# A change to a kernel

A Trainium2 kernel in raw Bass. Each change is traced through the code before it is run; then its result is given, and at the end why.

## The inputs

From the reference program:

~~~python
kernel_name = 'mk_cond_resid_d4_seqx_r2_c4d35f'
~~~

The reference program's inputs, by name, type and shape:

~~~text
x: float32 [16, 512, 512]
cond_1024: float32 [16, 512]
L0_cond_W1: float32 [512, 512]
L0_cond_b1: float32 [512]
L0_cond_W2: float32 [512, 512]
L0_cond_b2: float32 [512]
L1_cond_Wx: float32 [512, 512]
L1_cond_Wh: float32 [512, 512]
L1_cond_b: float32 [512]
L2_cond_W_f: float32 [512, 512]
L2_cond_b_f: float32 [512]
L2_cond_W_i: float32 [512, 512]
L2_cond_b_i: float32 [512]
L2_cond_W_h: float32 [512, 512]
L2_cond_b_h: float32 [512]
L3_cond_base_layer: float32 [512, 512]
L3_cond_w1: float32 [512, 512]
L3_cond_b1: float32 [512]
L3_cond_w2: float32 [512, 8192]
L3_cond_b2: float32 [8192]
L3_cond_ln_g: float32 [512]
L3_cond_ln_b: float32 [512]
~~~

## The kernel

This version passes the check below. Parts that the changes do not touch are left out, as marked.

~~~python
from contextlib import ExitStack
import concourse.bass as bass
from concourse import mybir
P = 128
B, T, D = 16, 512, 512
C = D // P
TS = 32
NBLK = T // TS
TOK = B * TS
RANK = 8
PADB = 32
EPS2 = 1e-8
# ... lines 13 to 19 left out
QUOTA = 6
# ... lines 21 to 23 left out
LAST_GROUPS = [("f", 0), ("i", 0), ("c", 0), ("f", 1), ("i", 1), ("c", 1), ("f", 2), ("i", 2), ("f", 3), ("i", 3), ("c", 2), ("c", 3)]
# ... lines 25 to 49 left out
def build(nc, x, cond, W1, b1, W2, b2, Wx, Wh, bx, Wf, bf, Wi, bi, Wc, bc, base, w1, c1, w2, c2, ln_g, ln_b, out):
    with ExitStack() as keep:
        def sb(name, shape, dt=F32):
            return keep.enter_context(nc.sbuf_tensor(name, shape, dt))
        ident = sb("ident", [P, P])
        condT = sb("condT", [P, C, PADB])
        x2_d, g_d, n_d = (nc.dram_tensor(s, [B, P, C, T], F32, kind="Internal").ap() for s in ("x2_d", "g_d", "n_d"))
        xa_d = nc.dram_tensor("xa_d", [RANK, B, D], F32, kind="Internal").ap()
        xb_d = nc.dram_tensor("xb_d", [B, 2 * RANK, D], F32, kind="Internal").ap()
        xnat = sb("xnat", [P, C, D])
        xnew = sb("xnew", [P, C, TOK])
        xt0 = sb("xt0", [P, C, TOK])
        xw = [sb(f"xw{q}", [P, TS, C, B]) for q in range(2)]
        hbuf = sb("hbuf", [P, TS, C, B])
        wx_hi, wx_lo = sb("wx_hi", [P, C, D], F32R), sb("wx_lo", [P, C, D], F32R)
# ... lines 65 to 73 stand in the diff
def by_chunk(steps):
    return steps[:].rearrange("p t c b -> p (t c b)").rearrange("p (c d) -> p c d", c=C)
def recurrence(nc, v):
# ... lines 77 to 82 stand in the diff
            return ctx.enter_context(nc.sbuf_tensor(name, shape, dt))
        def ps(name, shape):
            return ctx.enter_context(nc.psum_tensor(name, shape, F32))
        def sem(name):
            return ctx.enter_context(nc.semaphore(name))
        split = {k: (sb(f"{k}_hi", [P, C, D], F32R), sb(f"{k}_lo", [P, C, D], F32R)) for k in "fic"}
        split["x"] = v["wx_hi"], v["wx_lo"]
        wh_hi, wh_lo = (b[:].bitcast(F16).rearrange("p e (f d) -> p (e f) d", d=D) for b in (Sb, Pb))
        whs = sb("whs", [P, 4])
        sbx = sb("sbx", [P, C])
# ... lines 93 to 95 left out
        xt = [v["xt0"], U0]
        with ExitStack() as late:
            g_last, n_last = (late.enter_context(nc.sbuf_tensor(s, [P, C, TOK], F32)) for s in ("g_last", "n_last"))
        x1hi, x1lo = sb("x1hi", [P, C, TOK], F32R), sb("x1lo", [P, C, TOK], F32R)
        with ExitStack() as early:
            stage = [early.enter_context(nc.sbuf_tensor(f"stage{e}", [P, C, D], F32)) for e in range(2)]
# ... lines 102 to 119 left out
        raw = {"1": by_chunk(hbuf), "2": by_chunk(xw[1]), "f": stage[0][:], "i": stage[1][:],
               "c": gates[:, 0:C]}
        wT1, wT2, wx, wh, w1h = xt[1][:], gn[:], xt[0][:], gates[:, 0:C], by_chunk(xw[1])
# ... lines 123 to 125 left out
        crow, cent, ae = sb("crow", [B, D]), sb("cent", [B, D]), sb("ae", [B, D])
        lng, lnb = sb("lng", [B, D]), sb("lnb", [B, D])
        row = sb("row", [1, 3, D])
        ones = sb("ones", [1, PADB])
        stat = sb("stat", [B, 4])
        aeT = sb("aeT", [P, C, PADB])
        sg, hg, zs = (sb(s, [P, P]) for s in ("sg", "hg", "zs"))
        hT, hgT = sb("hT", [P, C, PADB]), sb("hgT", [P, C, PADB])
        (d_cond, d_w1, d_w2, d_wx, d_wh, d_f, d_i, d_c, d_rows, d_ln, d_h1, d_bias, d_c2) = (
            sem("p_" + s) for s in "d_cond d_w1 d_w2 d_wx d_wh d_f d_i d_c d_rows d_ln d_h1 d_bias d_c2".split())
        d_ring, d_lr = [sem(f"p_d_ring{e}") for e in range(3)], [sem(f"p_d_lr{e}") for e in range(2)]
        (s_id, s_one, s_pad, s_cols, s_colsT, s_wt, s_w1T, s_w1Tv, s_w2T, s_w2Tv, s_z, s_zc, s_v, s_sg, s_turn, s_turned, s_ln, s_ae,
         s_mx, s_amx, s_wh, s_wxh, s_wxl, s_wt3, s_w3h, s_w3l, s_hyp, s_lr) = (
# ... lines 139 to 147 stand in the diff
         s_gs, s_r, s_fr, s_in, s_g, s_n, s_h0) = (
            sem("r_" + s) for s in ("s_tr s_x1 s_x1h s_x1l s_mv s_xp s_xw s_rec s_pre0 s_pre s_h s_hs s_x2 s_x2h s_x2l s_f s_i s_c s_fs s_is "
                                    "s_gs s_r s_fr s_in s_g s_n s_h0").split())
        UP = C
        def cnt(j, per, pos):
            i, q = j
            return i * (2 * per) + (q * per + pos)
        def nxt(j):
            return (j[0], 1) if j[1] == 0 else (j[0] + 1, 0)
        def prv(j):
            return (j[0], 0) if j[1] == 1 else (j[0] - 1, 1)
        FIRST, LAST = (0, 0), (NBLK // 2 - 1, 1)
        def first(j, n=0):
            return isinstance(j[0], int) and 2 * j[0] + j[1] == n
        block = ctx.enter_context(nc.Block())
        @block.sync
        def _(sp):
            def load_x(t0):
                for a in range(C):
                    sp.dma_start(xnat[:, a, :], x[a * P // TS:(a + 1) * P // TS, bass.ds(t0, TS), :]).then_inc(d_x, 16)
            def spill(dst, src, b, m, done):
                sp.dma_start(dst[:, :, m, bass.ds(b[0] * (2 * TS) + b[1] * TS, TS)].rearrange("b p t -> p b t"),
                             src.rearrange("p (b t) -> p b t", t=TS)).then_inc(done, 16)
            def spill_x2(b):
                sp.wait_ge(s_x2, cnt(b, C, C))
                for m in range(C):
                    spill(x2_d, xt[b[1]][:, m, :], b, m, d_x2)
            def spill_gn(b, m):
                sp.wait_ge(s_g, cnt(b, C, UP + m + 1))
                spill(g_d, gst[:, m % 2, :], b, m, d_g[m % 2])
                sp.wait_ge(s_n, cnt(b, C, UP + m + 1))
                spill(n_d, nst[:, m % 2, :], b, m, d_n[m % 2])
# ... lines 180 to 189 left out
            def weight(dst, src, done):
                sp.dma_start(dst, src.rearrange("(c p) d -> p c d", p=P)).then_inc(done, 16)
            def as_row(src):
                return src.rearrange("(a d) -> a d", a=1)
            def unit(u):
# ... lines 195 to 199 left out
                sp.dma_start(ring[u % 3], v["w2"][k * P:(k + 1) * P, g * C * D:(g + 1) * C * D]).then_inc(d_ring[u % 3], 16)
            def factors_out(g):
                sp.wait_ge(s_lr, g + 1)
                for e in range(C):
                    src, d0 = lr[g % 2][e * PADB:e * PADB + B], (g % 2 * C + e) * (D // RANK)
                    if g < 2:
                        sp.dma_start(xa_d[:, :, d0:d0 + D // RANK].rearrange("r b d -> b r d"), src).then_inc(d_lr[g % 2], 16)
                    else:
                        for copy in range(2):
                            sp.dma_start(xb_d[:, copy * RANK:(copy + 1) * RANK, d0:d0 + D // RANK], src).then_inc(d_lr[g % 2], 16)
            sp.dma_start(crow[:], v["cond"]).then_inc(d_cond, 16)
            weight(raw["1"], v["W1"], d_w1)
            weight(raw["2"], v["W2"], d_w2)
            for n, k in enumerate(("b1", "b2", "c1")):
                sp.dma_start(row[:, n, :], as_row(v[k])).then_inc(d_rows, 16)
            weight(wx, v["Wx"], d_wx)
            for dst, k in ((lng, "ln_g"), (lnb, "ln_b")):
                sp.dma_start(dst[:], as_row(v[k]).to_broadcast([B, D])).then_inc(d_ln, 16)
            load_x(0)
            weight(wh, v["Wh"], d_wh)
            sp.dma_start(sbx[:], v["bx"].rearrange("(c p) -> p c", p=P), allow_slow_non_contiguous=True).then_inc(d_bias, 16)
            sp.wait_ge(s_wt, 2 * C)
            weight(w1h, v["w1"], d_h1)
            weight(raw["f"], v["Wf"], d_f)
            weight(raw["i"], v["Wi"], d_i)
            sp.wait_ge(s_tr, C)
            load_x(TS)
            sp.wait_ge(s_wh, 8)
            sp.wait_ge(s_z, 3)
            weight(raw["c"], v["Wc"], d_c)
            for k, w in (("f", "bf"), ("i", "bi"), ("c", "bc")):
                sp.dma_start(bias[k][:], v[w].rearrange("(c p) -> p c", p=P), allow_slow_non_contiguous=True).then_inc(d_bias, 16)
            for g in range(C):
                for e in range(C):
                    q = g * C + e
                    sp.dma_start(c2s[e * PADB:(e + 1) * PADB, g, :],
                                 as_row(v["c2"][q * D:(q + 1) * D]).to_broadcast([PADB, D])).then_inc(d_c2, 16)
            sp.wait_ge(s_tr, C * 2)
            load_x(2 * TS)
# ... lines 239 to 242 left out
            sp.wait_ge(s_tr, C * 3)
            load_x(3 * TS)
            factors_out(C - 1)
            spill_x2(FIRST)
            with sp.Fori(0, NBLK // 2 - 2) as i:
                for j, ahead in (((i, 1), 4), ((i + 1, 0), 5)):
                    middle(j, i * (2 * TS) + ahead * TS)
                    head(nxt(j))
            i = NBLK // 2 - 2
            middle((i, 1), 0)
# ... lines 253 to 272 stand in the diff
                sp.wait_ge(s_n, cnt(LAST, C, UP + m + 1))
                spill(n_d, n_last[:, m, :], LAST, m, d_last)
            sp.wait_ge(d_x, 16 * C * (NBLK + 1))
            for e in range(2):
                sp.wait_ge(d_lr[e], 16 * C * 3)
            sp.wait_ge(d_bias, 64)
        @block.tensor
        def _(pe):
            def transpose(p, m, a):
                if m == 0 and a == 0:
                    pe.wait_ge(d_x, cnt(p, 16 * C, 16 * C))
                if a == 0 and (m >= 2 or not first(p)):
                    pe.wait_ge(s_x1, cnt(p, C, m - 1))
                done = nc.tensor.transpose(trb[m % 2][:, a * P:(a + 1) * P], xnat[:, a, m * P:(m + 1) * P], ident[:])
                if a == C - 1:
                    done.then_inc(s_tr, 1)
            def step(j, t):
                pe.wait_ge(s_hs, cnt(j, TS, t + 1))
# ... lines 291 to 319 left out
            def group_mms(kind, m):
                hi, lo = split[kind]
                ahi, alo = (x1hi, x1lo) if kind == "x" else (x2hi, x2lo)
                return [(w[:, k, m * P:(m + 1) * P], a[:, k, :]) for k in range(C) for w, a in ((hi, ahi), (lo, ahi), (hi, alo))]
            def group_part(n, lo, hi, p, b):
                kind, m = GROUPS[n]
                if lo == 0:
                    if kind == "x":
                        pe.wait_ge(s_x1h, cnt(p, C, C))
                        pe.wait_ge(s_x1l, cnt(p, C, C))
                    else:
                        pe.wait_ge(s_x2h, cnt(b, C, C))
                        pe.wait_ge(s_x2l, cnt(b, C, C))
# ... lines 333 to 335 left out
                if hi == GM:
                    last.then_inc({"x": s_xp, "f": s_f, "i": s_i, "c": s_c}[kind], 1)
# ... lines 338 to 346 left out
            def factor_piece(u):
# ... lines 348 to 355 left out
                for e in range(C):
                    last = nc.tensor.matmul(lrp[g][e * PADB:(e + 1) * PADB, :], hgT[:, k, :], ring[u % 3][:, e * D:(e + 1) * D],
                                            start=(k == 0), stop=(k == C - 1), tile_position=(0, e * PADB))
                last.then_inc(s_hyp, 1)
            def first_block():
                at = 0
                for t in range(TS):
                    step(FIRST, t)
                    if t == 1:
                        pe.wait_ge(s_sg, 3)
                        nc.tensor.transpose(z, hg[:], ident[:]).then_inc(s_turn, 1)
# ... lines 367 to 373 left out
                    if t >= X_STEP and at < C * GM:
                        n, begin = at // GM, at % GM
# ... lines 376 to 381 left out
            def steps(j, lo, hi, l2=True, prep=True):
                b = prv(j) if not first(j) else None
                for t in range(lo, hi):
# ... lines 385 to 387 left out
                    at, end = t * QUOTA, (t + 1) * QUOTA
# ... lines 389 to 402 left out
            def turn_weight(src, c, dst, done):
                for r in range(C):
                    last = nc.tensor.transpose(dst[:, r * P:(r + 1) * P], src[:, r, c * P:(c + 1) * P], ident[:])
                last.then_inc(done, 1)
# ... lines 407 to 477 left out
            for n, (kind, m) in enumerate(LAST_GROUPS):
# ... lines 479 to 483 left out
                for e in range(2 * C):
                    if n == 0 and e % 2 == 0:
                        pe.wait_ge(s_x2h, cnt(LAST, C, e // 2 + 1))
                    nc.tensor.matmul(bank[n % 4][:], split[kind][e % 2][:, e // 2, m * P:(m + 1) * P], x2hi[:, e // 2, :], start=(e == 0), stop=False)
                if n == 0:
                    pe.wait_ge(s_x2l, cnt(LAST, C, C // 2))
# ... lines 490 to 494 left out
        def _(act):
# ... lines 496 to 498 left out
            def tanh(j, t):
                act.wait_ge(s_pre, cnt(j, TS, t + 1))
# ... lines 501 to 503 left out
                nc.scalar.activation(hbuf[:, t], pre[:], ACT.Tanh, scale=unscale).then_inc(s_h, 1)
            def x1_high(p, m):
                act.wait_ge(s_x1, cnt(p, C, m + 1))
                if not first(p):
                    act.wait_ge(s_xp, cnt(prv(p), C, C))
                nc.scalar.copy(x1hi[:, m, :], xnew[:, m, :]).then_inc(s_x1h, 1)
            def move(p, m):
                if not first(p) and not first(p, 1):
                    act.wait_ge(d_x2, cnt(p, 16 * C, -16 * C))
                    act.wait_ge(s_x2l, cnt(p, C, -C))
                act.wait_ge(s_x1, cnt(p, C, m + 1))
                nc.scalar.copy(xt[p[1]][:, m, :], xnew[:, m, :]).then_inc(s_mv, 1)
            def x2_high(b, m):
                act.wait_ge(s_x2, cnt(b, C, C))
                act.wait_ge(s_c, cnt(b, C, C))
                nc.scalar.copy(x2hi[:, m, :], xt[b[1]][:, m, :]).then_inc(s_x2h, 1)
            def input_products(p, m):
                act.wait_ge(s_xp, cnt(p, C, m + 1))
                nc.scalar.activation(xw[p[1]][:, :, m, :].rearrange("p t b -> p b t"), bank[m][:].rearrange("p (b t) -> p b t", t=TS),
                                     ACT.Identity, bias=sbx[:, m:m + 1], scale=whs[:, 2:3]).then_inc(s_xw, 1)
            def gate(b, kind, m, n=None):
                n = GROUPS.index((kind, m)) if n is None else n
                made, done, buf = (s_f, s_fs, fbuf) if kind == "f" else (s_i, s_is, ibuf)
                act.wait_ge(made, cnt(b, C, m + 1))
                act.wait_ge(s_g if kind == "f" else s_n, cnt(b, C, UP + m - 1))
                nc.scalar.activation(buf[:, m % 2, :], bank[n % 4][:], ACT.Sigmoid, bias=bias[kind][:, m:m + 1]).then_inc(done, 1)
            def forget_share(b, m):
                act.wait_ge(s_fr, cnt(b, C, UP + m + 1))
                if first(b, NBLK - 1):
                    dst = g_last[:, m, :]
                else:
                    act.wait_ge(d_g[m % 2], cnt(b, 16 * C // 2, 16 * (m // 2) + 16))
                    dst = gst[:, m % 2, :]
                nc.scalar.activation(dst, fbuf[:, m % 2, :], ACT.Copy, bias=EPS2).then_inc(s_g, 1)
            def weight_high(n):
                act.wait_ge(s_wt3, n + 1)
                nc.scalar.copy(split["fic"[n // C]][0][:, n % C, :], bank[n % 4][:]).then_inc(s_w3h, 1)
            def first_block():
                for t in range(TS):
# ... lines 543 to 577 left out
            for c in (0, 2):
                act.wait_ge(s_wt, c + 1)
                nc.scalar.copy(wT1[:, c, :], bank[c][:]).then_inc(s_w1T, 1)
            act.wait_ge(s_z, 1)
            nc.scalar.activation(sg[:], z, ACT.Sigmoid).then_inc(s_sg, 1)
            for c in (0, 2):
                act.wait_ge(s_wt, C + c + 1)
                nc.scalar.copy(wT2[:, c, :], bank[c][:]).then_inc(s_w2T, 1)
            act.wait_ge(d_wx, 16)
            for c in range(C):
                nc.scalar.copy(split["x"][0][:, c, :], wx[:, c, :]).then_inc(s_wxh, 1)
# ... lines 589 to 606 left out
            steps((0, 1), 0, HEAD, l2=False)
            with act.Fori(0, NBLK // 2 - 1) as i:
                sigmoid_table()
                for j in ((i, 1), (i + 1, 0)):
                    steps(j, HEAD, TS)
                    steps(nxt(j), 0, HEAD)
            sigmoid_table()
            steps(LAST, HEAD, TS, prep=False)
            for m in range(C):
                x2_high(LAST, m)
# ... lines 617 to 641 stand in the diff
                pool.wait_ge(s_x1h, cnt(p, C, m + 1))
                nc.gpsimd.tensor_tensor(x1lo[:, m, :], xnew[:, m, :], x1hi[:, m, :].bitcast(F32), ALU.subtract).then_inc(s_x1l, 1)
            def x2_low(b, m):
                pool.wait_ge(s_x2h, cnt(b, C, m + 1))
                nc.gpsimd.tensor_tensor(x2lo[:, m, :], xt[b[1]][:, m, :], x2hi[:, m, :].bitcast(F32), ALU.subtract).then_inc(s_x2l, 1)
            def add_h(j, s):
                pool.wait_ge(s_h, cnt(j, 2 * TS, 2 * STAGE * (s + 1)))
                if s == 0:
                    pool.wait_ge(s_mv, cnt(j, C, C))
                xs = xt[j[1]][:].rearrange("p c (b t) -> p c b t", t=TS)[:, :, :, s * STAGE:(s + 1) * STAGE]
                nc.gpsimd.tensor_tensor(xs, xs, hbuf[:, s * STAGE:(s + 1) * STAGE].rearrange("p t c b -> p c b t"), ALU.add).then_inc(s_x2, 1)
            def shares(b, m):
                pool.wait_ge(s_r, cnt(b, C * PIECES, PIECES * (m + 1)))
                nc.gpsimd.tensor_tensor(ibuf[:, m % 2, :], ibuf[:, m % 2, :], rbuf[:, m % 2, :], ALU.mult).then_inc(s_in, 1)
                forget_part(b, m)
            def forget_part(b, m):
                pool.wait_ge(s_r, cnt(b, C * PIECES, PIECES * (m + 1)))
                nc.gpsimd.tensor_tensor(fbuf[:, m % 2, :], fbuf[:, m % 2, :], rbuf[:, m % 2, :], ALU.mult).then_inc(s_fr, 1)
# ... lines 660 to 686 left out
            nc.gpsimd.memset(ident[:], 0.0).then_inc(s_id, 1)
            nc.gpsimd.memset(ones[:], 1.0).then_inc(s_one, 1)
            pool.wait_ge(s_id, 1)
            nc.gpsimd.affine_select(out=ident[:], in_=ident[:], compare_op=ALU.not_equal, fill=1.0, base=0,
                                    pattern=[[-1, P]], channel_multiplier=1).then_inc(s_id, 1)
            for c in range(C):
                pool.wait_ge(s_wxh, c + 1)
                nc.gpsimd.tensor_tensor(split["x"][1][:, c, :], wx[:, c, :], split["x"][0][:, c, :].bitcast(F32), ALU.subtract).then_inc(s_wxl, 1)
# ... lines 695 to 702 left out
            with pool.Fori(0, NBLK // 2 - 1) as i:
# ... lines 704 to 706 left out
            middle(LAST, prep=False)
            for m in range(C // 2):
                x2_low(LAST, m)
            shares(prv(LAST), C - 1)
            def first_u(m):
                if m == 0:
                    pool.wait_ge(d_x2, 16 * C * NBLK)
                    pool.wait_ge(s_x2h, C * NBLK)
                    pool.wait_ge(s_lowd, C // 2)
                    pool.wait_ge(s_xc, 1)
                pool.wait_ge(s_nc, m + 1)
                pool.wait_ge(s_bS, m + 1)
                nc.gpsimd.tensor_tensor(U0[:, m, :], nin[0][:, m, :], Sb[:, m % 2, :], ALU.mult).then_inc(s_bu, 1)
            def first_x(m):
# ... lines 721 to 734 stand in the diff
                first_x(m)
            pool.wait_ge(d_last, 16 * 2 * C)
        @block.vector
        def _(dve):
            def x1_gated(p, m):
                dve.wait_ge(s_tr, cnt(p, C, m + 1))
                if not first(p):
                    dve.wait_ge(s_mv, cnt(prv(p), C, m + 1))
                    dve.wait_ge(s_x1l, cnt(prv(p), C, C if first(p, 1) else m + 1))
                nc.vector.tensor_tensor(xnew[:, m, :].rearrange("p (b t) -> p b t", t=TS), trb[m % 2][:].rearrange("p (b t) -> p b t", t=TS),
                                        gate2[:, m, :].unsqueeze(2).to_broadcast([P, B, TS]), ALU.mult).then_inc(s_x1, 1)
            def gate_sum(b, m):
# ... lines 747 to 750 left out
                nc.vector.scalar_tensor_tensor(rbuf[:, m % 2, :], fbuf[:, m % 2, :], EPS2, ibuf[:, m % 2, :], ALU.add, ALU.add).then_inc(s_gs, 1)
# ... lines 752 to 756 left out
            def new_info(b, m, n=None):
                n = GROUPS.index(("c", m)) if n is None else n
                dve.wait_ge(s_c, cnt(b, C, UP + m + 1))
                dve.wait_ge(s_in, cnt(b, C, UP + m + 1))
                if first(b, NBLK - 1):
                    dst = n_last[:, m, :]
                else:
                    dve.wait_ge(d_n[m % 2], cnt(b, 16 * C // 2, 16 * (m // 2) + 16))
                    dst = nst[:, m % 2, :]
                nc.vector.scalar_tensor_tensor(dst, bank[n % 4][:], bias["c"][:, m:m + 1], ibuf[:, m % 2, :],
                                               ALU.add, ALU.mult).then_inc(s_n, 1)
            def work(j, t, item, l2, prep):
# ... lines 769 to 772 left out
                elif l2 and (t >= HEAD or not first(j)):
# ... lines 774 to 778 left out
                    else:
                        new_info(b, m)
            def weight_low(n):
                dve.wait_ge(s_w3h, n + 1)
                nc.vector.tensor_tensor(split["fic"[n // C]][1][:, n % C, :], bank[n % 4][:], split["fic"[n // C]][0][:, n % C, :].bitcast(F32),
                                        ALU.subtract).then_inc(s_w3l, 1)
            def factors(g):
                dve.wait_ge(s_hyp, C * (g + 1))
                dve.wait_ge(d_c2, 16 * C * C)
                if g >= 2:
                    dve.wait_ge(d_lr[g % 2], 16 * C)
                nc.vector.tensor_tensor(lr[g % 2], lrp[g][:].rearrange("p (d r) -> p r d", r=RANK),
                                        c2s[:, g, :].rearrange("p (d r) -> p r d", r=RANK), ALU.add).then_inc(s_lr, 1)
            def first_work(item):
# ... lines 793 to 803 left out
                else:
                    for e in range(2):
                        dve.wait_ge(d_lr[e], 16 * C * 3)
            def steps(j, lo, hi, l2=True, prep=True, early=DVE_EARLY, late=DVE_LATE, work=work):
                for t in range(lo, hi):
                    if t == 0:
                        dve.wait_ge(s_xw, cnt(j, C, C))
                    dve.wait_ge(s_rec, cnt(j, TS, t + 1))
                    nc.vector.tensor_tensor(pre0[:], rec[:, :, 0, :], xw[j[1]][:, t], ALU.add).then_inc(s_pre0, 1)
                    dve.wait_ge(s_pre0, cnt(j, TS, t + 1))
                    nc.vector.tensor_tensor(pre[:], rec[:, :, 1, :], pre0[:], ALU.add).then_inc(s_pre, 1)
                    for item in early.get(t, []):
                        work(j, t, item, l2, prep)
                    dve.wait_ge(s_h, cnt(j, 2 * TS, 2 * t + 2))
                    nc.vector.tensor_tensor(hs[:, :, 1, :], hbuf[:, t], hs[:, :, 0, :], ALU.subtract).then_inc(s_hs, 1)
# ... lines 819 to 825 left out
            for n, s in enumerate((s_c, s_fs, s_is, s_fr, s_in, s_g, s_n)):
                nc.vector.memset(pre0[:, 0, n:n + 1], 0.0).then_inc(s, UP)
            for n, s in enumerate(d_g + d_n):
                nc.vector.memset(pre0[:, 1, n:n + 1], 0.0).then_inc(s, 16)
            dve.wait_ge(d_cond, 16)
            nc.vector.tensor_reduce(stat[:, 0:1], crow[:], axis=AX.X, op=ALU.add).then_inc(s_ln, 1)
            dve.wait_ge(s_ln, 1)
            nc.vector.scalar_tensor_tensor(cent[:], stat[:, 0:1].to_broadcast([B, D]), -1.0 / D, crow[:], ALU.mult, ALU.add).then_inc(s_ln, 1)
# ... lines 834 to 837 left out
            nc.vector.tensor_scalar(stat[:, 2:3], stat[:, 1:2], 1.0 / D, LN_EPS, ALU.mult, ALU.add).then_inc(s_ln, 1)
# ... lines 839 to 844 left out
            nc.vector.tensor_tensor(hg[:], z, sg[:], ALU.mult).then_inc(s_v, 1)
# ... lines 846 to 852 left out
            nc.vector.scalar_tensor_tensor(cent[:], cent[:], stat[:, 0:1], lng[:], ALU.mult, ALU.mult).then_inc(s_ln, 1)
            dve.wait_ge(s_ln, 7)
            nc.vector.tensor_tensor(ae[:], cent[:], lnb[:], ALU.add).then_inc(s_ae, 1)
            dve.wait_ge(s_turn, 2)
            by_batch = turned.rearrange("p (c b) -> p c b", c=C)[:, :, 0:B]
            nc.vector.tensor_scalar(gate2[:], by_batch, 2.0, None, ALU.add).then_inc(s_turned, 1)
# ... lines 859 to 865 left out
            for m in range(2, C):
                dve.wait_ge(s_x1h, m + 1)
                nc.vector.tensor_tensor(x1lo[:, m, :], xnew[:, m, :], x1hi[:, m, :].bitcast(F32), ALU.subtract).then_inc(s_x1l, 1)
# ... lines 869 to 873 left out
            nc.vector.tensor_scalar(whs[:, 3:4], whs[:, 0:1], 2.0 ** -14, None, ALU.mult).then_inc(s_wh, 1)
            nc.vector.tensor_scalar(whs[:, 1:2].bitcast(I32), whs[:, 0:1].bitcast(I32), -1, 254 << 23, ALU.mult, ALU.add).then_inc(s_wh, 1)
            dve.wait_ge(s_wh, 4)
            nc.vector.tensor_scalar(whs[:, 2:3], whs[:, 1:2], 2.0 ** 14, None, ALU.mult).then_inc(s_wh, 1)
            dve.wait_ge(s_wh, 5)
            nc.vector.tensor_scalar(wh_hi, wh, whs[:, 2:3], None, ALU.mult).then_inc(s_wh, 1)
            dve.wait_ge(s_wh, 6)
            nc.vector.scalar_tensor_tensor(wh_lo, wh, whs[:, 2:3], wh_hi, ALU.mult, ALU.subtract).then_inc(s_wh, 1)
# ... lines 882 to 884 left out
            nc.vector.tensor_scalar(sbx[:], sbx[:], whs[:, 2:3], None, ALU.mult).then_inc(s_wh, 1)
            dve.wait_ge(s_turn, 3)
            nc.vector.tensor_scalar(h0wh[:], by_batch, whs[:, 2:3], None, ALU.mult).then_inc(s_turned, 1)
            dve.wait_ge(s_xw, C)
            dve.wait_ge(s_turned, 3)
            nc.vector.tensor_tensor(xw[0][:, 0], xw[0][:, 0], h0wh[:], ALU.add).then_inc(s_h0, 1)
            dve.wait_ge(s_h0, 1)
            steps(FIRST, 0, TS, early=DVE_FIRST_EARLY, late=DVE_FIRST_LATE, work=lambda j, t, item, l2, prep: first_work(item))
            steps((0, 1), 0, HEAD, early={}, late=DVE_SECOND_LATE, work=lambda j, t, item, l2, prep: first_work(item))
            with dve.Fori(0, NBLK // 2 - 1) as i:
                for j in ((i, 1), (i + 1, 0)):
                    steps(j, HEAD, TS)
                    steps(nxt(j), 0, HEAD)
            steps(LAST, HEAD, TS, prep=False)
            for m in range(C // 2, C):
                dve.wait_ge(s_x2h, cnt(LAST, C, m + 1))
                nc.vector.tensor_tensor(x2lo[:, m, :], xt[1][:, m, :], x2hi[:, m, :].bitcast(F32), ALU.subtract).then_inc(s_lowd, 1)
            for t in range(HEAD):
                for item in DVE_EARLY.get(t, []) + DVE_LATE.get(t, []):
# ... lines 904 to 915 stand in the diff
                    dve.wait_ge(s_bu, m - 1)
                nc.vector.tensor_tensor_scan(Sb[:, m % 2, ::-1], gin[0][:, m, ::-1], zero, 1.0, ALU.mult, ALU.add).then_inc(s_bS, 1)
                if m >= 2:
                    dve.wait_ge(s_bx, m - 1)
                nc.vector.tensor_tensor_scan(Pb[:, m % 2, :], gin[0][:, m, :], zero, condT[:, m, 0:1], ALU.mult, ALU.add).then_inc(s_bP, 1)
            def first_sum(m):
                dve.wait_ge(s_bu, m + 1)
                nc.vector.tensor_tensor_scan(U0[:, m, :], one, U0[:, m, :], 0.0, ALU.mult, ALU.add).then_inc(s_bH, 1)
# ... lines 924 to 959 stand in the diff
    x2_d, g_d, n_d, xa_d, xb_d, d_x2, d_last = (v[k] for k in "x2_d g_d n_d xa_d xb_d d_x2 d_last".split())
    with ExitStack() as ctx:
        def sb(name, shape, dt=F32):
            return ctx.enter_context(nc.sbuf_tensor(name, shape, dt))
        def ps(name, shape):
            return ctx.enter_context(nc.psum_tensor(name, shape, F32))
        def sem(name):
            return ctx.enter_context(nc.semaphore(name))
        NT = T // P
        PAIR = 2 * RANK
        GRP = 32
        YR = 2 * GRP + PAIR
        LOW_BY_DVE = 2
        U = [U0, sb("U1", [P, C, T])]
# ... lines 974 to 980 stand in the diff
        xbs = [sb(f"xbs{q}", [YR, D], F32R) for q in range(2)]
        ys = [sb(f"ys{q}", [YR, T], F32R) for q in range(2)]
        oout = sb("oout", [P, NT, D])
        start = sb("start", [P, 32])
# ... lines 985 to 991 stand in the diff
         s_yp, s_yh, s_yl, s_op, s_o) = (
            sem("t_" + s) for s in ("s_zero s_xat s_xah s_xal s_xag s_P s_S s_u s_xp s_H s_x3 s_x3h s_lowd s_lowp s_xbh s_xbl "
                                    "s_yp s_yh s_yl s_op s_o").split())
        def cnt(b, per, pos):
            i, q = b
            return i * (2 * per) + (q * per + pos)
        def nxt(b):
            return (b[0], 1) if b[1] == 0 else (b[0] + 1, 0)
        def number(b):
            return b[0] * 2 + b[1]
        def grp(tile, g, n=PAIR):
            return tile[g * GRP:g * GRP + n, :]
        block = ctx.enter_context(nc.Block())
        @block.sync
        def _(sp):
            streams = ((gin, g_d, d_g), (nin, n_d, d_n), (xin, x2_d, d_x))
            def load(q, b):
                for dst, src, done in streams:
                    sp.dma_start(dst[q], src[bass.ds(b, 1)].rearrange("a p c t -> (a p) c t")).then_inc(done[q], 16)
            def load_factor(q, b):
                for g in range(3):
                    sp.dma_start(grp(xbr[q], g), xb_d[bass.ds(b, 1), :, :].rearrange("a r d -> (a r) d")).then_inc(d_xb[q], 16)
            def load_ahead(b):
                sp.wait_ge(s_P, cnt(b, C, C))
                sp.wait_ge(s_S, cnt(b, C, C))
                sp.wait_ge(s_u, cnt(b, C, C))
                sp.wait_ge(s_xp, cnt(b, C, C))
                load(b[1], number(b) + 2)
                sp.wait_ge(s_xbl, cnt(b, 1, 1))
                load_factor(b[1], number(b) + 2)
            def store(b):
# ... lines 1023 to 1029 stand in the diff
            load_factor(0, 0)
            load_factor(1, 1)
            sp.wait_ge(d_last, 16 * 2 * C)
            load_ahead((0, 0))
            with sp.Fori(0, B // 2 - 2) as i:
                for q in range(2):
                    load_ahead(nxt((i, q)))
                    store((i, q))
            load_ahead((B // 2 - 2, 1))
            for q in range(2):
                store((B // 2 - 2, q))
            for q in range(2):
                store((B // 2 - 1, q))
            for t in range(NT):
                sp.wait_ge(d_out[t], 16 * (B + 1))
        @block.vector
        def _(dve):
            def scans(b, m):
                q = b[1]
                if m == 0:
                    dve.wait_ge(d_g[q], b[0] * 16 + 16)
                dve.wait_ge(s_u, cnt(b, C, m - 1))
                nc.vector.tensor_tensor_scan(Sb[:, m % 2, ::-1], gin[q][:, m, ::-1], zero, 1.0, ALU.mult, ALU.add).then_inc(s_S, 1)
                dve.wait_ge(s_xp, cnt(b, C, m - 1))
                nc.vector.tensor_tensor_scan(Pb[:, m % 2, :], gin[q][:, m, :], zero, condT[:, m, bass.ds(number(b), 1)],
                                             ALU.mult, ALU.add).then_inc(s_P, 1)
            def sum_u(b, m):
                dve.wait_ge(s_u, cnt(b, C, m + 1))
                nc.vector.tensor_tensor_scan(U[b[1]][:, m, :], one, U[b[1]][:, m, :], 0.0, ALU.mult, ALU.add).then_inc(s_H, 1)
            def add_sum(b, m):
                dve.wait_ge(s_xp, cnt(b, C, m + 1))
                dve.wait_ge(s_H, cnt(b, C, m + 1))
                nc.vector.tensor_tensor(X[b[1]][:, m, :], X[b[1]][:, m, :], U[b[1]][:, m, :], ALU.add).then_inc(s_x3, 1)
            def x3_low(b, m):
                dve.wait_ge(s_x3h, cnt(b, C, m + 1))
                nc.vector.tensor_tensor(x3lo[b[1]][:, m, :], X[b[1]][:, m, :], x3hi[b[1]][:, m, :].bitcast(F32), ALU.subtract).then_inc(s_lowd, 1)
            def factor_low(b):
                dve.wait_ge(s_xbh, cnt(b, 1, 1))
                nc.vector.tensor_tensor(grp(xbs[b[1]], 1), grp(xbr[b[1]], 1), grp(xbs[b[1]], 1).bitcast(F32), ALU.subtract).then_inc(s_xbl, 1)
            def y_low(b):
                dve.wait_ge(s_yh, cnt(b, 1, 1))
                nc.vector.tensor_tensor(grp(ys[b[1]], 2), grp(yp[b[1]], 2), grp(ys[b[1]], 2).bitcast(F32), ALU.subtract).then_inc(s_yl, 1)
            def body(b, ahead=True, behind=None):
                for m in range(C):
                    if ahead:
                        scans(nxt(b), m)
                    sum_u(b, m)
                    if m == 1 and behind:
                        y_low(behind)
                    if m == C - 1:
                        factor_low(b)
# ... lines 1081 to 1087 stand in the diff
                x3_low((0, 0), m)
            dve.wait_ge(s_xah, 1)
            nc.vector.tensor_tensor(xa[:, :, :, RANK:PAIR], xat[:].rearrange("p c r b -> p c b r"),
                                    xa[:, :, :, 0:RANK].bitcast(F32), ALU.subtract).then_inc(s_xal, 1)
            factor_low((0, 0))
            for m in range(C):
                scans((0, 1), m)
            with dve.Fori(0, B // 2 - 1) as i:
                body((i, 1), True, (i, 0))
                body((i + 1, 0), True, (i, 1))
            body((B // 2 - 1, 1), False, (B // 2 - 1, 0))
            y_low((B // 2 - 1, 1))
        @block.gpsimd
        def _(pool):
            def times_n(b, m):
                q = b[1]
                if m == 0:
                    pool.wait_ge(d_n[q], b[0] * 16 + 16)
                pool.wait_ge(s_S, cnt(b, C, m + 1))
                nc.gpsimd.tensor_tensor(U[q][:, m, :], nin[q][:, m, :], Sb[:, m % 2, :], ALU.mult).then_inc(s_u, 1)
            def add_P(b, m):
                q = b[1]
                if m == 0:
                    pool.wait_ge(d_x[q], b[0] * 16 + 16)
                pool.wait_ge(s_P, cnt(b, C, m + 1))
                nc.gpsimd.tensor_tensor(X[q][:, m, :], xin[q][:, m, :], Pb[:, m % 2, :], ALU.add).then_inc(s_xp, 1)
            def x3_low(b, m):
                pool.wait_ge(s_x3h, cnt(b, C, m + 1))
                nc.gpsimd.tensor_tensor(x3lo[b[1]][:, m, :], X[b[1]][:, m, :], x3hi[b[1]][:, m, :].bitcast(F32), ALU.subtract).then_inc(s_lowp, 1)
            def body(b, ahead=True, before=None):
                if before:
                    pool.wait_ge(s_x3, cnt(before, C, C))
# ... lines 1120 to 1139 left out
        def _(act):
            def free(b):
                act.wait_ge(s_op, cnt(b, NT, NT))
            def x3_high(b, m):
                act.wait_ge(s_x3, cnt(b, C, m + 1))
                nc.scalar.copy(x3hi[b[1]][:, m, :], X[b[1]][:, m, :]).then_inc(s_x3h, 1)
            def factor_high(b):
                act.wait_ge(d_xb[b[1]], b[0] * 48 + 48)
                nc.scalar.copy(xbs[b[1]][:], xbr[b[1]][:]).then_inc(s_xbh, 1)
            def factor_groups(b):
                nc.scalar.copy(xag[b[1]][:].rearrange("p c (g r) -> p c g r", r=GRP)[:, :, :, 0:PAIR],
                               xa[:, :, bass.ds(number(b), 1), :].to_broadcast([P, C, 3, PAIR])).then_inc(s_xag, 1)
            def y_high(b):
                act.wait_ge(s_yp, cnt(b, 1, 1))
                nc.scalar.copy(ys[b[1]][:], yp[b[1]][0:YR, :]).then_inc(s_yh, 1)
            def put_out(b, t):
                act.wait_ge(s_op, cnt(b, NT, 2 * NT + t + 1))
                act.wait_ge(d_out[t], number(b) * 16 + 16)
                nc.scalar.copy(oout[:, t, :], outp[t][:]).then_inc(s_o, 1)
# ... lines 1159 to 1171 left out
            nc.scalar.copy(xa[:, :, :, 0:RANK], xat[:].rearrange("p c r b -> p c b r")).then_inc(s_xah, 1)
# ... lines 1173 to 1181 left out
            for t in range(NT):
                put_out((B // 2 - 1, 1), t)
        @block.tensor
        def _(pe):
            def product(b, t):
                q = b[1]
                pe.wait_ge(s_o, cnt(b, NT, t + 1))
                tok = slice(t * P, (t + 1) * P)
                for m in range(C):
                    for e, (a, w) in enumerate(((x3hi[q], bhi), (x3lo[q], bhi), (x3hi[q], blo))):
                        nc.tensor.matmul(outp[t][:], a[:, m, tok], w[:, m, :], start=(m == 0 and e == 0), stop=False)
            def low_rank(b, t):
                q = b[1]
                nc.tensor.matmul(outp[t][:], ys[q][:, t * P:(t + 1) * P], xbs[q][:], start=False, stop=True).then_inc(s_op, 1)
            pe.wait_ge(d_xa, 16)
# ... lines 1197 to 1239 left out
~~~

## The check

Each version is built for the chip and then run in the instruction-level simulator with its race detector on. The run must end, and the outputs must be finite and agree with the reference within bounds. A version can fail by a data race, a semaphore race, a deadlock, NaN or inf, wrong values, a read of memory that it has not written, or a refusal by the build. The simulator fills memory that was never written with NaN and refuses most reads of bytes that still belong to an earlier tile.

## Change 1, to the kernel above

~~~diff
--- before.py
+++ after.py
@@ -65,9 +65,10 @@
         U0, X0 = sb("U0", [P, C, T]), sb("X0", [P, C, T])
         Sb, Pb = sb("Sb", [P, 2, T]), sb("Pb", [P, 2, T])
         const = sb("const", [P, 2])
-        gin, nin, xin, braw = [xnew[:], by_chunk(xw[0])], [by_chunk(hbuf), by_chunk(xw[1])], [xt0[:], xnat[:]], xnat[:]
+        xar = sb("xar", [P, D])
+        gin, nin, xin, braw = [xnew[:], by_chunk(hbuf)], [by_chunk(xw[0]), by_chunk(xw[1])], [xt0[:], xnat[:]], xnat[:]
         bhi, blo = wx_hi, wx_lo
-        d_x2, d_last = (keep.enter_context(nc.semaphore(s)) for s in ("d_x2", "d_last"))
+        d_x2, d_last, d_xa = (keep.enter_context(nc.semaphore(s)) for s in ("d_x2", "d_last", "d_xa"))
         one, zero = (const[:, e:e + 1].to_broadcast([P, T]) for e in range(2))
         recurrence(nc, locals())
         tail(nc, locals())
@@ -77,6 +78,7 @@
     x, ident, condT = v["x"], v["ident"], v["condT"]
     x2_d, g_d, n_d, xa_d, xb_d = (v[k] for k in "x2_d g_d n_d xa_d xb_d".split())
     xnat, xnew, xw, hbuf, gin, nin, xin, braw, bhi, blo = (v[k] for k in "xnat xnew xw hbuf gin nin xin braw bhi blo".split())
+    xar, d_xa = v["xar"], v["d_xa"]
     U0, X0, Sb, Pb, const, one, zero = (v[k] for k in "U0 X0 Sb Pb const one zero".split())
     with ExitStack() as ctx:
         def sb(name, shape, dt=F32):
@@ -139,9 +141,9 @@
             sem("p_" + s) for s in ("s_id s_one s_pad s_cols s_colsT s_wt s_w1T s_w1Tv s_w2T s_w2Tv s_z s_zc s_v s_sg s_turn s_turned s_ln s_ae "
                                     "s_mx s_amx s_wh s_wxh s_wxl s_wt3 s_w3h s_w3l s_hyp s_lr").split())
         d_x2, d_last = v["d_x2"], v["d_last"]
-        d_early0 = [sem(f"r_d_early{n}") for n in range(3)]
+        d_early0, d_early = ([sem(f"r_d_early{b}{n}") for n in range(3)] for b in range(2))
         s_gc, s_nc, s_xc, s_bS, s_bP, s_bu, s_bx, s_bH = (sem("r_" + s) for s in "s_gc s_nc s_xc s_bS s_bP s_bu s_bx s_bH".split())
-        d_x, d_early, d_base = (sem("r_" + s) for s in "d_x d_early d_base".split())
+        d_x, d_base = (sem("r_" + s) for s in "d_x d_base".split())
         s_b2, s_bh, s_lowd = (sem("r_" + s) for s in "s_b2 s_bh s_lowd".split())
         d_g, d_n = ([sem(f"r_d_{s}{e}") for e in range(2)] for s in "gn")
         (s_tr, s_x1, s_x1h, s_x1l, s_mv, s_xp, s_xw, s_rec, s_pre0, s_pre, s_h, s_hs, s_x2, s_x2h, s_x2l, s_f, s_i, s_c, s_fs, s_is,
@@ -253,20 +255,29 @@
             head((i + 1, 0))
             middle((i + 1, 0), None)
             head(LAST)
+            done2, done1 = T - 2 * TS, T - TS
+            sp.wait_ge(s_x1l, C * (NBLK + 1))
+            sp.wait_ge(d_x2, 16 * C * (NBLK - 1))
+            sp.wait_ge(s_x2l, C * (NBLK - 1))
+            for e in range(2):
+                sp.wait_ge(d_g[e], 16 * (C // 2 * (NBLK - 2) + 1))
+                sp.wait_ge(d_n[e], 16 * (C // 2 * (NBLK - 2) + 1))
+                sp.wait_ge(d_lr[e], 16 * C * (e + 1))
+            for n, (dst, src, end) in enumerate(((gin, g_d, done2), (nin, n_d, done2), (xin, x2_d, done1))):
+                sp.dma_start(dst[0][:, :, 0:end], src[0, :, :, 0:end]).then_inc(d_early0[n], 16)
+            weight(braw, v["base"], d_base)
+            sp.dma_start(xar[:], xa_d.rearrange("r b d -> (r b) d")).then_inc(d_xa, 16)
             middle(LAST, None)
-            sp.wait_ge(d_x2, 16 * C * (NBLK - 1))
             spill_x2(LAST)
             for m in range(2, C):
                 spill_gn(prv(LAST), m)
             for e in range(2):
                 sp.wait_ge(d_g[e], 16 * (C // 2 * (NBLK - 1) + 1))
                 sp.wait_ge(d_n[e], 16 * (C // 2 * (NBLK - 1) + 1))
-            early = T - TS
-            for n, (dst, src) in enumerate(((gin, g_d), (nin, n_d), (xin, x2_d))):
-                sp.dma_start(dst[0][:, :, 0:early], src[0, :, :, 0:early]).then_inc(d_early0[n], 16)
-            weight(braw, v["base"], d_base)
-            for dst, src in ((gin, g_d), (nin, n_d)):
-                sp.dma_start(dst[1][:, :, 0:early], src[1, :, :, 0:early]).then_inc(d_early, 16)
+            for n, (dst, src) in enumerate(((gin, g_d), (nin, n_d))):
+                sp.dma_start(dst[0][:, :, done2:done1], src[0, :, :, done2:done1]).then_inc(d_early0[n], 16)
+            for n, (dst, src) in enumerate(((gin, g_d), (nin, n_d))):
+                sp.dma_start(dst[1][:, :, 0:done1], src[1, :, :, 0:done1]).then_inc(d_early[n], 16)
             for m in range(C):
                 sp.wait_ge(s_g, cnt(LAST, C, UP + m + 1))
                 spill(g_d, g_last[:, m, :], LAST, m, d_last)
@@ -617,25 +628,22 @@
             forget_share(prv(LAST), C - 1)
             def last_cols(m):
                 act.wait_ge(s_g, UP + C * (NBLK - 1) + m + 1)
-                for b in range(2):
-                    done = nc.scalar.copy(gin[b][:, m, T - TS:], g_last[:, m, b * TS:(b + 1) * TS])
-                done.then_inc(s_gc, 1)
+                nc.scalar.copy(gin[0][:, m, T - TS:], g_last[:, m, 0:TS]).then_inc(s_gc, 1)
+            for c in range(C):
+                act.wait_ge(s_b2, c + 1)
+                nc.scalar.copy(bhi[:, c, :], braw[:, c, :]).then_inc(s_bh, 1)
             for kind, m in LAST_GROUPS[:-2]:
                 if kind != "c":
                     gate(LAST, kind, m, LAST_GROUPS.index((kind, m)))
                 if kind == "i" and m:
                     forget_share(LAST, m - 1)
-                if (kind, m) == ("i", 2):
-                    act.wait_ge(d_early0[0], 16)
-                    act.wait_ge(d_early, 32)
-                    last_cols(0)
-                    last_cols(1)
-                    for c in range(C):
-                        act.wait_ge(s_b2, c + 1)
-                        nc.scalar.copy(bhi[:, c, :], braw[:, c, :]).then_inc(s_bh, 1)
-            last_cols(2)
+                    if m == 1:
+                        act.wait_ge(d_early0[0], 32)
+                    last_cols(m - 1)
             forget_share(LAST, C - 1)
-            last_cols(3)
+            last_cols(C - 1)
+            act.wait_ge(d_early[0], 16)
+            nc.scalar.copy(gin[1][:, :, T - TS:], g_last[:, :, TS:2 * TS])
         @block.gpsimd
         def _(pool):
             def x1_low(p, m):
@@ -721,14 +729,15 @@
                 pool.wait_ge(s_xc, 1)
                 pool.wait_ge(s_bP, m + 1)
                 nc.gpsimd.tensor_tensor(X0[:, m, :], xin[0][:, m, :], Pb[:, m % 2, :], ALU.add).then_inc(s_bx, 1)
+            pool.wait_ge(d_early0[2], 16)
+            nc.gpsimd.tensor_copy(xin[0][:, :, T - TS:], xt[1][:, :, 0:TS]).then_inc(s_xc, 1)
             shares(LAST, 0)
             shares(LAST, 1)
-            pool.wait_ge(d_early0[2], 16)
-            nc.gpsimd.tensor_copy(xin[0][:, :, T - TS:], xt[1][:, :, 0:TS]).then_inc(s_xc, 1)
+            first_u(0)
+            first_x(0)
             shares(LAST, 2)
-            for m in range(2):
-                first_u(m)
-                first_x(m)
+            first_u(1)
+            first_x(1)
             forget_part(LAST, C - 1)
             for m in range(2, C):
                 first_u(m)
@@ -904,12 +913,9 @@
                     work(nxt(LAST), t, item, True, False)
             def last_cols(m):
                 if m == 0:
-                    dve.wait_ge(d_early0[1], 16)
-                    dve.wait_ge(d_early, 32)
+                    dve.wait_ge(d_early0[1], 32)
                 dve.wait_ge(s_n, UP + C * (NBLK - 1) + m + 1)
-                for b in range(2):
-                    done = nc.vector.tensor_copy(nin[b][:, m, T - TS:], n_last[:, m, b * TS:(b + 1) * TS])
-                done.then_inc(s_nc, 1)
+                nc.vector.tensor_copy(nin[0][:, m, T - TS:], n_last[:, m, 0:TS]).then_inc(s_nc, 1)
             def first_scans(m):
                 dve.wait_ge(s_gc, m + 1)
                 if m >= 2:
@@ -924,36 +930,39 @@
                 dve.wait_ge(s_bx, m + 1)
                 dve.wait_ge(s_bH, m + 1)
                 nc.vector.tensor_tensor(X0[:, m, :], X0[:, m, :], U0[:, m, :], ALU.add)
-            for m in range(C):
+            dve.wait_ge(d_base, 16)
+            for c in range(C):
+                at = slice(c * P, (c + 1) * P)
+                nc.vector.scalar_tensor_tensor(braw[:, c, at], ident[:], 2.0, braw[:, c, at], ALU.mult, ALU.add).then_inc(s_b2, 1)
+            def shares_of(m):
                 gate_sum(LAST, m)
                 recip(LAST, m, 0, PIECES)
-                if m < 2:
-                    new_info(LAST, m, LAST_GROUPS.index(("c", m)))
-                if m == 1:
-                    dve.wait_ge(d_base, 16)
-                    for c in range(C):
-                        at = slice(c * P, (c + 1) * P)
-                        nc.vector.scalar_tensor_tensor(braw[:, c, at], ident[:], 2.0, braw[:, c, at], ALU.mult, ALU.add).then_inc(s_b2, 1)
-                if m == 2:
-                    last_cols(0)
-                    last_cols(1)
-                    first_scans(0)
-                    first_scans(1)
-            new_info(LAST, 2, LAST_GROUPS.index(("c", 2)))
+            def info(m):
+                new_info(LAST, m, LAST_GROUPS.index(("c", m)))
+                last_cols(m)
+            shares_of(0)
+            for c in range(C):
+                dve.wait_ge(s_bh, c + 1)
+                nc.vector.tensor_tensor(blo[:, c, :], braw[:, c, :], bhi[:, c, :].bitcast(F32), ALU.subtract)
+            info(0)
+            shares_of(1)
+            info(1)
+            first_scans(0)
+            shares_of(2)
+            first_scans(1)
+            first_sum(0)
+            shares_of(3)
+            info(2)
             dve.wait_ge(s_r, C * PIECES * NBLK)
             nc.vector.tensor_tensor(ibuf[:, 1, :], ibuf[:, 1, :], rbuf[:, 1, :], ALU.mult).then_inc(s_in, 1)
-            new_info(LAST, 3, LAST_GROUPS.index(("c", 3)))
-            last_cols(2)
-            last_cols(3)
             first_scans(2)
-            first_sum(0)
             first_sum(1)
+            info(3)
             first_scans(3)
-            dve.wait_ge(s_bh, C)
+            dve.wait_ge(d_early[1], 16)
+            nc.vector.tensor_copy(nin[1][:, :, T - TS:], n_last[:, :, TS:2 * TS])
             first_sum(2)
             first_sum(3)
-            for c in range(C):
-                nc.vector.tensor_tensor(blo[:, c, :], braw[:, c, :], bhi[:, c, :].bitcast(F32), ALU.subtract)
 def tail(nc, v):
     condT, out, ident = v["condT"], v["out"], v["ident"]
     gin, nin, xin, bhi, blo, U0, X0, Sb, Pb, one, zero = (v[k] for k in "gin nin xin bhi blo U0 X0 Sb Pb one zero".split())
@@ -974,7 +983,6 @@
         X = [X0, sb("X1", [P, C, T])]
         x3hi = [sb(f"x3hi{q}", [P, C, T], F32R) for q in range(2)]
         x3lo = [sb(f"x3lo{q}", [P, C, T], F32R) for q in range(2)]
-        xar = sb("xar", [P, D])
         xa = sb("xa", [P, C, B, PAIR], F32R)
         xag = [sb(f"xag{q}", [P, C, 3 * GRP], F32R) for q in range(2)]
         xbr = [sb(f"xbr{q}", [YR, D]) for q in range(2)]
@@ -985,7 +993,7 @@
         yp = [ps(f"yp{q}", [P, T]) for q in range(2)]
         outp = [ps(f"outp{i}", [P, D]) for i in range(NT)]
         xat = ps("xat", [P, C, RANK, B])
-        d_xa = sem("t_d_xa")
+        xar, d_xa = v["xar"], v["d_xa"]
         d_g, d_n, d_x, d_xb = ([sem(f"t_d_{s}{q}") for q in range(2)] for s in ("g", "n", "x", "xb"))
         d_out = [sem(f"t_d_out{t}") for t in range(NT)]
         (s_zero, s_xat, s_xah, s_xal, s_xag, s_P, s_S, s_u, s_xp, s_H, s_x3, s_x3h, s_lowd, s_lowp, s_xbh, s_xbl,
@@ -1023,7 +1031,6 @@
                 for t in range(NT):
                     sp.wait_ge(s_o, cnt(b, NT, NT + t + 1))
                     sp.dma_start(out[bass.ds(number(b), 1), t * P:(t + 1) * P, :].rearrange("a p d -> (a p) d"), oout[:, t, :]).then_inc(d_out[t], 16)
-            sp.dma_start(xar[:], xa_d.rearrange("r b d -> (r b) d")).then_inc(d_xa, 16)
             sp.wait_ge(d_x2, 16 * C * NBLK)
             sp.dma_start(xin[1], x2_d[1]).then_inc(d_x[1], 16)
             sp.wait_ge(s_zero, 2)
@@ -1081,7 +1088,7 @@
                     add_sum(b, m)
                     if 0 < m <= LOW_BY_DVE:
                         x3_low(b, m - 1)
-            ups = [(s, 16) for s in d_out + d_g + d_n + d_x[:1]] + [(s, C) for s in (s_S, s_P, s_u, s_xp, s_H, s_x3)] + [(s_o, NT), (s_op, 2 * NT)]
+            ups = [(s, C) for s in (s_x3, s_S, s_P, s_u, s_xp, s_H)] + [(s_o, NT), (s_op, 2 * NT)] + [(s, 16) for s in d_out + d_g + d_n + d_x[:1]]
             for n, (s, up) in enumerate(ups):
                 nc.vector.memset(start[:, n:n + 1], 0.0).then_inc(s, up)
             for m in range(LOW_BY_DVE):
~~~

### Trace

1. The diff in order:
- build: `xar` [P, D] becomes a long-lived tensor. `gin[1]` moves from xw[0] to hbuf, and `nin[0]` moves from hbuf to xw[0]. `d_xa` joins the long-lived semaphores.
- recurrence: `d_early0` and `d_early` each become three semaphores.
- sync: block-0 loads, base (into xnat) and xar move ahead of `middle(LAST, None)`, with waits on s_x1l, d_x2, s_x2l, d_g, d_n, d_lr. Columns done2:done1 and the block-1 loads follow later.
- scalar: base copies come first. `last_cols` is interleaved and covers gin[0] only; gin[1]'s last columns come at the end.
- gpsimd: the xin[0] copy moves ahead; first_u/first_x 0 and 1 move around shares(LAST, 2).
- vector: base work is earlier, and scans and sums are interleaved with gates. nin[1]'s last columns come late.
- tail: xar and d_xa come from v, and `ups` is reordered.

2. Can `sp.wait_ge(s_x1l, C * (NBLK + 1))` = 68 be met? load_x runs for t0 = 0, 32, 64, 96, then 12 times in the Fori, then once more in `middle((i, 1), 0)`: 17 loads. The end waits `d_x, 16 * C * (NBLK + 1)`, so a dummy block 16 is prepared. Block 2 is transposed during block 0, so block 16 is during block 14, before `prep=False`. Each prepared block yields C low parts, 17 × 4 = 68. This is met.

3. Do the other SP waits hold? head(LAST) issues x2 of block 14, so d_x2 reaches 16·4·15 = 960. d_g starts at 16 and gains 32 per block: blocks 0..13 give 16 + 14·32 = 464 = 16·(2·14+1). s_x2l 60 is block 14's low part. None of these depends on middle(LAST), which handles block 14's m = 0 and 1. No cycle appears in the printed lines.

4. `sp.wait_ge(d_lr[e], 16 * C * (e + 1))` gives 64 and 128. Is 128 ambiguous? d_lr[1] gets 64 from g=1 and 128 from g=3. factors(3) waits for 64 before lr[1] is rewritten, so at 128 the g=1 writes to xa_d are in. Also, vector's first_work waits `d_lr[e], 16 * C * 3` long before it makes x1 for block 16, and s_x1l 68 follows that. All increments therefore precede this wait; xa_d is complete when xar reads it.

5. Are the early reads of DRAM written? done2 = 448 covers blocks 0..13 of g and n, matching 464. done1 = 480 covers blocks 0..14 of x2, matching 960. The later load of 448:480 follows `16 * (C // 2 * (NBLK - 1) + 1)` = 496, block 14. They agree.

6. Are the early destinations free while LAST runs?
- xnew (gin[0]): the readers x1_high and x1_low of block 16 are behind 68.
- xnat (braw): its transposes and the dummy load come before x1, so also behind 68.
- xw[0] (nin[0]): last read at t=31 of block 14. That step gives s_h, then s_x2, s_x2h and s_x2l 60, so the read is behind the wait.
- xt0 (xin[0]): the spill by d_x2 960, x2_low by s_x2l 60.

7. Could the dummy block 16 still write xt0 through `move`, or xw[0] through `input_products`, during LAST? Both belong to preparation for the next block. scalar calls `steps(LAST, HEAD, TS, prep=False)`, but LAST's first HEAD steps run with prep on. move(16) waits for d_x2 960 and s_x2l 60, the very values SP waits for, so if it ran it would race. The bodies of steps and GROUPS are left out, so where these items sit is not visible. It remains an open risk, without a printed line that shows it.

8. hbuf as gin[1]: loaded after spill_x2(LAST) and after d_g 496. The latter needs s_r of block 14, m=3, which vector produces after its LAST steps, so its last hbuf reads are behind. add_h is behind s_x2 64.

9. bhi over wx_hi: scalar now writes it before the LAST gates. The x products that read wx_hi stand ahead on PE of the matmul that brings s_c to the count x2_high(LAST) waits for, and scalar passes that wait before the base copies, so those reads are done. The base copy waits s_b2, which follows d_base. blo is written after `dve.wait_ge(s_bh, c + 1)`, and that covers the diagonal add in braw through scalar's s_b2 wait.

10. Is there a cycle in the new order? By hand:
- vector: base, shares_of(0), blo, info(0). info(0) needs pool's shares(LAST, 0), whose only new predecessor is `d_early0[2]`, issued early.
- shares_of(1), info(1): pool's shares(LAST, 1) is before first_u(0).
- first_scans(0) needs s_gc 1: scalar at ("i", 1), after d_early0[0] = 32. SP gets there after spilling block 14, which needs nothing from LAST's gates.
- pool first_u(0) needs s_nc 1 and s_bS 1; first_x(0) needs s_bP 1. All are given before vector's shares_of(2).
- first_scans(1) needs s_gc 2, from forget_share(LAST, 1), whose s_fr comes from shares(LAST, 1).
- info(2) needs shares(LAST, 2), next on pool after first_x(0).
- first_scans(2) needs s_gc 3, at ("i", 3). Its gate wants s_n at UP+62, which info(1) gave.
- first_sum(1) needs first_u(1): s_nc 2 and s_bS 2 are there. forget_part 3 then gives scalar the last s_gc for first_scans(3).
Nothing waits on something behind itself.

11. Slots: first_scans(2) rewrites Sb[0] and Pb[0] after s_bu 1 and s_bx 1. Vector's own s_in increment for m=3 comes after info(2) waited for the pool's third, so s_in stays unambiguous.

12. U0 is also xt[1]. first_u(0) waits d_x2 1024, s_x2h 64, s_lowd 2 and s_xc 1, so the spill, both low parts and the xin copy have read it.

13. Last columns: n=0 and n=1 get two DMAs each, and both consumers wait 32; xin gets one and pool waits 16. gin[1] and nin[1] wait 16 each before writing columns 480:512, and g_last and n_last are complete by the s_g and s_n waits just before.

14. Tail: v is build's locals(), with xar and d_xa bound before the calls. PE still waits d_xa 16. `ups` uses under 32 columns of start. xar adds 2 KiB during the recurrence; that total cannot be formed, since allocations are left out. Semaphores stay under the 256 on the core, of which some are reserved.

15. Weighing: the riskiest new access is the load into xnew, xw[0] and xt0 while LAST runs; it is closed for visible users by s_x1l 68, d_x2 960 and s_x2l 60. What remains is a dummy-block write in unseen lines (a race) and the unseen space total. The printed lines show no fault, so a pass is forecast.

Verdict before the run: it passes the check (chance of passing: 66 in 100).

### Result

The version passed the check.

## Why change 1 passed

A near version failed with a semaphore race:

~~~text
SemaphoreRace: DVE (I-9136) waits for semaphore $195 r_s_in >= 67, which can be met by Pool (I-7526) (incremented it to 67) and also by DVE (I-9133) (incremented it to 68): on hardware the wait may pass after either.
~~~

From that version to this one:

~~~diff
--- before.py
+++ after.py
@@ -953,7 +953,7 @@
             first_sum(0)
             shares_of(3)
+            info(2)
             dve.wait_ge(s_r, C * PIECES * NBLK)
             nc.vector.tensor_tensor(ibuf[:, 1, :], ibuf[:, 1, :], rbuf[:, 1, :], ALU.mult).then_inc(s_in, 1)
-            info(2)
             first_scans(2)
             first_sum(1)
~~~

The place most easily broken is the counting semaphore `s_in`, which two engines raise for LAST. It starts at UP = 4 and gains 4 in each of 15 blocks, so it stands at 64. Pool's `shares(LAST, 0)`, `shares(LAST, 1)` and `shares(LAST, 2)` bring 65, 66 and 67, and vector's own `tensor_tensor` on `ibuf[:, 1, :]` brings one more for m = 3.

`info(2)` waits for `cnt(LAST, C, UP + m + 1)` = 56 + 4 + 7 = 67. In the passing version `info(2)` stands before vector's increment, so only Pool's third can complete 67. Vector's increment is then the 68th, for which `info(3)` waits.

In the near version vector's multiply stood first. The message names the pair: the wait for 67 "can be met by Pool (I-7526)" and "also by DVE (I-9133)". With Pool only at 66, vector's own increment would make 67, and `new_info` would read `ibuf[:, 0, :]` before Pool had multiplied it (likely; not run on a chip).

The deciding rule is that an increment which a wait did not count, but which could meet it in place of one that it counted, must be ordered after the wait or after the increments that the wait counted; the message reports a case that is neither. The count comes from the code. The kernel before the change likewise had `new_info(LAST, 2, ...)` ahead of that multiply.

The trace in hindsight. Step 11 decided it: vector's `s_in` increment "comes after info(2) waited for the pool's third", which is exactly the order the near version reverses. Step 10 supplies the other half, that `shares(LAST, 2)` can run before `info(2)` without a cycle. The recounts hold: 68, 960, 464, 496, 60, and 66 for the gate at ("i", 3). One clause of step 1 is false: `d_early0` was already three semaphores before the change, and only `d_early` grows, from one to three; no later step rests on it.

Steps 3, 7 and 8 rested partly on left-out bodies (`middle`, `steps`, `work`). The run settles for the simulator step 7's doubt about a write to `xt0` or `xw[0]` by block 16, and step 14's space total. The closing step named the early loads as riskiest; the near run points to `s_in` instead.

To carry over. When a reordering moves an engine's own increment of a counting semaphore that another engine also raises, check that its waits for the other engine's lower counts still come before that increment, or that the increment is ordered after the other engine's increments that those waits count.
